# A change to a kernel

A Trainium2 kernel in raw Bass. Each change is traced through the code before it is run; then its result is given, and at the end why.

## The inputs

The reference program's inputs, by name, type and shape:

~~~text
x: float32 [16, 128, 256]
ctx_2048: float32 [16, 128, 256]
mask_BxS2_if1: int32 [16, 128]
L0_attn_W_to_kv: float32 [64, 256]
L0_attn_W_compress: float32 [32, 64]
L0_attn_ln_gamma: float32 [32]
L0_attn_ln_beta: float32 [32]
L0_attn_W_q_comp: float32 [32, 32]
L0_attn_W_kv_comp: float32 [64, 32]
L0_attn_W_comp2lat: float32 [64, 32]
L0_attn_W_out_res: float32 [256, 64]
L0_attn_b_out_res: float32 [256]
L0_xattn_w_q: float32 [256, 256]
L0_xattn_w_k: float32 [64, 256]
L0_xattn_w_v: float32 [64, 256]
L0_xattn_w_o: float32 [256, 256]
L0_xattn_b_o: float32 [256]
L0_ffn_gate_weight: float32 [32, 256]
L0_ffn_gate_up_proj: float32 [32, 192, 256]
L0_ffn_down_proj: float32 [32, 256, 96]
~~~

## The kernel

This version passes the check below. Parts that the changes do not touch are left out, as marked.

~~~python
import itertools
import concourse.bass as bass
from concourse import mybir
from contextlib import ExitStack
NB, P, D = 16, 128, 256
KC = D // P
NE, NI, TOP = 32, 96, 8
SENT = 7
NG, HG, HD = 8, 4, 8
GD = NG * HD
DL, DC = 64, 32
QR = GD // 2
CR = 3 * QR
KR = CR + 1
MR = KR + NG
BIG = 1e30
EPS = 1e-5
KEEP = 0.8
H = 64
VW = 66
VP = P + 16
NTOK = NB * P
SLOTS = NTOK // P
NFULL = NTOK * SENT // P
# ... lines 25 to 31 stand in the diff
NLATE = NBLK - NA
DUMMY = NE * (SLOTS + 1)
REG = SLOTS + 1
ROW = D + NE + TOP + 1
PITCH = 304
NRING = 5
# ... lines 38 to 44 stand in the diff
C1 = 3 * P + 4 * DC + NG
C2 = P + NE + NE + NFULL + SLOTS + NE + 4 + TOP + NB + 1
PERIOD = 18.74
AT = {
    "PE": {"r4": -3.9, "r6": 0.5, "r7": 3.5, "kv": 5.8, "r8": 6.8, "r9": 7.9, "r11": 9.9, "r12": 11.9, "kT": 11.0, "r13": 15.3,
           "wqs": 16, "r15": 18.5, "r16": 20.4, "r17": 23.7, "r17b": 25.7, "mx0": 27.1, "mx1": 27.7, "mx2": 28.4, "mx3": 29.2, "mx4": 30.1, "mx5": 31,
           "c": 32.9, "sm": 34.4, "s0": 34.5, "s1": 35.6, "s2": 36.1, "s3": 36.6, "s4": 36.8, "s5": 37.6, "pv0": 38.9, "pv1": 40.2,
           "vt": 43.5, "oT": 46.6, "wo": 50.8, "xT": 56.9, "lg": 58.0, "rk": 62.9, "la1": 74.5 + (SEEN - 1) * PERIOD,
           "la2": 80 + (SEEN - 1) * PERIOD, "la3": 86.2 + (SEEN - 1) * PERIOD},
    "ACT": {"mk": -7, "r7": 5.7, "kv": 6.3, "r8": 7.3, "r10": 8.2, "r11": 9.3, "r12": 12, "kT": 11.5, "r15": 18.9, "r16": 21.4,
           "r17": 24.6, "r17b": 26.4, "c": 33.8, "s0": 34.9, "s1": 36.4, "s2": 37, "s3": 37.6, "s4": 38.1, "s5": 39.4, "pv1": 41.8,
           "oT": 46.9, "xT": 57.8, "g1": 60.1},
    "DVE": {"r1": -17.3, "mi": -9.85, "r4": -3.1, "r5": -1.5, "r6": 1.1, "r7": 4.8, "mk": 6, "kv": 7.6, "r9": 8.6, "r10": 14.1, "r13": 16.1,
           "wqc": 17, "r16": 22.2, "mx0": 27.9, "mx1": 28.6, "mx2": 29.3, "mx3": 30.2, "mx4": 31, "mx5": 31.5,
            "vt": 43.5, "wo": 51.8, "n3": 55.7, "g1": 58.7, "g2": 60.6, "g3": 61.3, "g4": 61.5, "g5": 61.8, "g6": 62.1,
           "po": 62.9, "g7": 64, "g8": 73.7, "g9": 74.2, "g10": 75.2, "g11": 75.4, "g12": 75.6, "g13": 75.8, "la1": 77.4 + (SEEN - 1) * PERIOD,
           "la2": 83 + (SEEN - 1) * PERIOD, "la3": 86.5 + (SEEN - 1) * PERIOD},
    "POOL": {"r1": -12, "r4": -2.2, "r7": 3.9, "r13": 17.4, "kL": 29.5, "r17": 46.3, "wo": 51.5, "xT": 60, "sc0": 74.6, "sc1": 77.4, "sc2": 80.5,
           "sc3": 82.6, "sc4": 84.5, "sc5": 86.4, "sc6": 87.7},
    "SP": {"ldx": -6.0, "ldc": -2.0, "n3": 42.5, **{f"w{n}": 25.0 + 12.0 * n for n in range(10)}}}
ONCE = {"mi", "mk", "wqs", "wqc", "la1", "la2", "la3"} | {f"w{n}" for n in range(10)}
PAIR0, PAIR = 47.1, 3.2
SOON = {"g7": (0, -1.2, 0), **{f"g{n}": (-6, -10.6, -12.5) for n in range(8, 14)}, **{f"sc{k}": (-5, -9.26 + 1.1 * k - (0, 2.8, 5.9, 8, 9.9, 11.8, 13.1)[k], -11 + 1.1 * k - (0, 2.8, 5.9, 8, 9.9, 11.8, 13.1)[k]) for k in range(SENT)}}
END = {
    "PE": {"oT": 46.9, "wo": 50.1, "xT": 53.3, "lg": 56.5, "rk": 59.7},
    "ACT": {"oT": 47.3, "xT": 53.6, "g1": 57},
    "DVE": {"wo": 50.6, "n3": 52.2, "g1": 56.9, "g2": 57.9, "g3": 58, "g4": 58.1, "g5": 58.2, "po": 60.3, "g6": 61, "g7": 61.1},
    "POOL": {"r17": 28.5, "wo": 51.3}}
PAIRS = {
    "PE": {"T0": 41.5, "T1": 41.6, "G0": 45.2, **{f"P{q}": PAIR0 + PAIR * q for q in range(EARLY)}, "cn": 59.8, "pk": 63},
    "ACT": {"xt0": 42, "xt1": 42.1, "th0": 46.6, **{f"P{q}": PAIR0 + 0.4 + PAIR * q for q in range(EARLY)}},
    "DVE": {**{f"me{q}": PAIR0 - 2.7 + PAIR * q for q in range(EARLY + 1)}, "me0": 44.2, **{f"ab{q}": PAIR0 - 0.3 + PAIR * q for q in range(EARLY + 1)}, "ab0": 47,
            "cn": 60.5, "pl": 63.8},
    "POOL": {"st0": 56, "st1": 57.5, "st2": 59, "st3": 60.5, "st4": 65.2},
    "SP": {}}
def when(engine, step, at, b):
    if b == NB - 1 and step in END.get(engine, {}):
        at = END[engine][step]
    elif b >= SEEN and step in SOON:
        at += SOON[step][b - SEEN]
    return at + PERIOD * b
ORDER = {e: [(s, b) for _, s, b in sorted([(when(e, s, at, b), s, b) for s, at in steps.items() for b in range(NB) if s not in ONCE or b == 0]
                                          + [(at + PERIOD * (NB - 1), s, 0) for s, at in PAIRS[e].items()])] for e, steps in AT.items()}
ENDING = [(s, NB - 1) for s in ("oT", "wo", "xT", "lg", "rk")]
# ... lines 89 to 94 left out
def decoder_kernel(nc, x, xT, ctxT, maskT, wgu, wd, gateT, wtokv, wcompT, woutresT, wc2l, wqkv, gb, bout, bo,
# ... lines 96 to 98 left out
    with ExitStack() as ctx:
# ... lines 100 to 141 left out
        x2 = sb("x2", [P, NB, D])
        ctx_all = sb("ctx_all", [P, 2 * D])
        ctx_sb = [ctx_all[:, p * D:(p + 1) * D].rearrange("p (k n) -> p k n", k=KC) for p in range(2)]
        mcol = sb("mcol", [P, NB], i32)
        padcol = sb("padcol", [P, NB])
# ... lines 147 to 163 left out
        KA = [KA_all[:, p * NG * P:(p + 1) * NG * P].rearrange("p (g m) -> p g m", g=NG) for p in range(2)]
        va, vaL = two("va", [P, 2 * VP]), two("vaL", [P, 2 * VP])
        va_g = [v[:, :].rearrange("p (n w) -> p n w", n=2)[:, :, 0:P].rearrange("p n (k c) -> p n k c", c=32) for v in va]
        vaL_g = [v[:, :].rearrange("p (n w) -> p n w", n=2)[:, :, 0:P].rearrange("p n (i k c) -> p n i k c", k=2, c=32) for v in vaL]
        NM = sb("NM", [P, 4, 32])
        PT = sb("PT", [P, NG, HG, P])
        KL = sb("KL", [P, NG * H], f32r)
        VC = sb("VC", [P, 2, HG, P])
        rdx = two("rdx", [P, NG * HG])
        rowb = two("rowb", [P, PITCH])
        nlmax = [one(), one()]
        ev, mr1, mr2 = two("ev", [P, NE + TOP]), sb("mr1", [P, NE + TOP]), sb("mr2", [P, NE + TOP])
        e8, e7, kept, out8, e8k = (sb(n, [P, TOP]) for n in ("e8", "e7", "kept", "out8", "e8k"))
        tot, rtot, ksum, rk = (one() for _ in range(4))
        cum = [sb(f"cum{n}", [P, 2 * TOP]) for n in range(4)]
        M16, Msum = two("M16", [P, NE], bf16), two("Msum", [P, NE], bf16)
        ce0, pt = sb("ce0", [P, NE]), sb("pt", [P, NE])
        idx = two("idx", [P, TOP], i32)
        stack, seen4 = sb("stack", [P, 5 * NE], bf16), sb("seen4", [P, 4 * NE], bf16)
        cc, jnk = sb("cc", [P, 3]), con[:, P:P + 5 * SLOTS].rearrange("p (n s) -> p n s", n=5)
        ge, oh = con[:, P + 5 * SLOTS:P + 5 * SLOTS + NLATE], sb("oh", [P, NLATE])
        begun, old, whole, low, nmine, excl, incl, v2, vr, taken = (one() for _ in range(10))
        NPICK = 2 * NLATE
        pick, pickp = sb("pick", [P, NPICK]), sb("pickp", [P, NE])
        found = pool_a[:, 8 * PITCH:8 * PITCH + NPICK]
        tbl_i = sb("tbl_i", [P, PADS_AT + NE], i32)
        tbl_f, mine = sb("tbl_f", [P, NBLK]), sb("mine", [P, NBLK])
        pad = sb("pad", [P, PITCH])
        xblk = [u.rearrange("p (j d) -> p j d", j=2) for u in [pool_a[:, n * 2 * PITCH:(n + 1) * 2 * PITCH] for n in range(4)]
                + [u[:, :, :, :].rearrange("p a t c -> p (a t c)")[:, 0:2 * PITCH].bitcast(f32) for u in qN]]
        flat, room = PT[:, :, :, :].rearrange("p s h n -> p (s h n)"), iter(range(0, 4096, 2 * NI))
        def shared(n):
            return [flat[:, at:at + n] for at in (next(room) for _ in range(2))]
        dst_all = sb("dst_all", [P, 2 * NDST], i32)
        kjnk, ksl, dst = con[:, 3 * P - 4 * TOP:3 * P].rearrange("p (n k) -> p n k", n=4), two("ksl", [P, 2]), [dst_all[:, 2 * n:2 * n + 2] for n in range(NDST)]
        wjnk, wsl = con[:, 3 * P:3 * P + 4 * NE].rearrange("p (a e) -> p a e", a=4), two("wsl", [P, 2])
        th, av, hv = ([u.rearrange("p (j n) -> p j n", j=2) for u in shared(2 * NI)] for _ in range(3))
        xTb = [flat[:, at:at + 2 * D].rearrange("p (j d) -> p j d", j=2) for at in (1536, 2048)]
        yb = [flat[:, at:at + 2 * D].rearrange("p (j d) -> p j d", j=2) for at in (2560, 3072, 3584)] + [wq_sb[:, :, :], ctx_all[:, :].rearrange("p (j d) -> p j d", j=2), sb("yb5", [P, 2, D])[:, :, :]]
        hTb = [VC[0:NI, n, 0:2, :] for n in range(2)]
        spent = wgu_sb[:, :, :, :].rearrange("p k e n -> p (k e n)")
        NFIN = 5
        fin = [pool_a[:, 18 * D - SENT * D:]] + [u[:, 0:SENT * D].bitcast(f32) for u in (KA_all, Q2_all)] + [spent[:, n * SENT * D:(n + 1) * SENT * D] for n in range(2)]
# ... lines 207 to 213 stand in the diff
        END_PS = bank[7][:, :]
        def ring_bank(use, b):
            if (use, b) in ENDING:
                return END_PS
            return RING[TURN[use, b] % NRING]
        PER = dict(Q2=2, Q3c=2, qT=2, mx=6, rmax=6, s=6, e=6, pv=2, cu=4, gu=2, keep=2, mr1=2, e8=2, fsum=4)
        names = ("wsum w_tok w_first w_kv w_small w_more wgu wd setup_v setup_g setup_p folded zw "
                 "cen mv1 xeps c mvc rsc chat chatT chT qkv rc rsn qk v_sb qkT qkT_sb "
                 "ss smax p rden pT pT_sb oT oT_sb o1 x1 mv2 rs2 x1b x1nT x1nT_sb q qh ql qT Q2 "
                 "kv klo va vl kl kT KA pc tokrow pad padded "
                 "mx rmax cT Q3c s e pv vc vt rdx on oT2 oT2_sb wo x2 ve mv3 rs3 x2n "
                 "xT xT_sb lg nlmax eall e8 mr1 M16 rtot cu keep e8k mr2 ce0 rk ce rnk pt p8 idx ms "
                 "tab snap grp cums pick lists "
                 "XT xtc gu th av bv hT hts Y yc w k dst fsum fadd").split()
        S = {n: ctx.enter_context(nc.semaphore("s_" + n)) for n in names}
        def several(name, n):
            S[name] = [ctx.enter_context(nc.semaphore(f"s_{name}{k}")) for k in range(n)]
        for name, n in (("rest", 2), ("x_in", 2), ("xT_in", 2), ("ctx_in", 2), ("sc", 2), ("bl", FEED), ("pr", FEED), ("fin", NFIN), ("out", 4)):
            several(name, n)
        def nth(name, b, k=1):
            return b * PER.get(name, 1) + k
        def landed(b, n=1):
            return 16 * n * (b // 2 + 1)
        def stored(eng, q):
            eng.wait_ge(S["pr"][q % FEED], 32 * (q // FEED) + 16 * BLOCKS[q])
        block = ctx.enter_context(nc.Block())
        def schedule(engine, steps):
            for step, b in ORDER[engine]:
                steps[step](b)
        @block.sync
        def _(sp):
            def small(name, *loads):
                for dst, src in loads:
                    sp.dma_start(dst, src).then_inc(S[name], 16)
            def ldx_both(b):
                sp.dma_start(xin[b % 2][:, :], x[b]).then_inc(S["x_in"][b % 2], 16)
                sp.dma_start(xinT[b % 2].rearrange("p (k n) -> p k n", k=KC), xT[b]).then_inc(S["xT_in"][b % 2], 16)
            def ldx(b):
                if b >= 2:
                    sp.wait_ge(S["x1"], nth("x1", b - 2))
                if b != 1:
                    ldx_both(b)
                if b == 0:
# ... lines 257 to 291 left out
            sp.wait_ge(S["x1b"], NB)
            sp.wait_ge(S["x1nT"], NB)
            kept = []
            four, blk = [sp.alloc_register(f"four{n}") for n in range(4)], {}
            def load_four(at, most):
                sp.load(four, tbl_i[0:1, at:at + 4])
                return [sp.snap(r, min_val=0, max_val=most) for r in four]
            for q in range(NPAIR):
                if 2 * q == NA:
                    sp.wait_ge(S["lists"], 4)
                    sp.wait_ge(S["padded"], 16 * (NE + 1))
                    for p in range(2):
                        sp.wait_ge(S["sc"][p], 16 * SENT * NB // 2)
                if q % 2 == 0:
                    blk = load_four(ROWS_AT + 2 * q, NE * REG * P)
                if q == 4:
                    sp.wait_ge(S["qT"], nth("qT", NB - 1, 2))
# ... lines 309 to 319 left out
                if q - 11 in FETCH:
                    store(FETCH[q - 11])
                    kept.append(FETCH[q - 11])
            for b in range(NB):
                if b not in kept:
                    store(b)
            for n in range(4):
                sp.wait_ge(S["out"][n], 16 * NB // 4)
        @block.gpsimd
        def _(pool):
# ... lines 330 to 357 left out
            gp.memset(stack[:, 0:NE], 0.0).then_inc(S["setup_g"], 1)
# ... lines 359 to 362 left out
            gp.memset(Msum[1][:, :], 0.0).then_inc(S["setup_g"], 1)
# ... lines 364 to 394 left out
            def xT(b):
# ... lines 396 to 399 left out
                if b == 0:
                    gp.tensor_copy(pad[:, ROW - 1:ROW], tok8[:, NB:NB + 1]).then_inc(S["pad"], 1)
# ... lines 402 to 423 left out
        def _(act):
# ... lines 425 to 431 left out
            def mk(_):
                act.wait_ge(S["w_first"], 16)
                for p in range(2):
                    copy(Q2[p][CR:KR, :, :, :, :].rearrange("p f a h n -> p (f a h n)"), own8[CR:KR, 0:1].to_broadcast([1, 2 * HG * P]))
# ... lines 436 to 459 left out
            def r16(b):
                act.wait_ge(S["q"], nth("q", b))
                act.wait_ge(S["rs2"], nth("rs2", b))
                ac.activation(qN[b % 2][:, :, 0:2, :], R_PS[b % 2][:, 0:D].rearrange("p (a c) -> p a c", c=QR).unsqueeze(2).to_broadcast([P, HG * 2, 2, QR]),
# ... lines 464 to 471 left out
            def kv(b):
                o = ring_bank("kv", b)
                act.wait_ge(S["kv"], nth("kv", b))
                copy(kN3[b % 2][:, :, 0:3:2, :], o[:, 0:GD].rearrange("p (f c) -> p f c", f=2).unsqueeze(2).to_broadcast([P, 2, 2, QR]))
# ... lines 476 to 495 left out
            def c(b):
                act.wait_ge(S["cT"], nth("cT", b))
                for half in (1, 0):
                    for pair in range(2):
                        at = 32 * (2 * half + pair)
                        last = copy(Q2[b % 2][CR:MR, :, half, 2 * pair:2 * pair + 2, :].rearrange("p f h n -> p f (h n)"),
                                    ring_bank("c", b)[at:at + 1 + NG, 0:P].unsqueeze(1).to_broadcast([1 + NG, 2, P]))
# ... lines 503 to 505 left out
                    act.wait_ge(S["s"], nth("s", b, i + 1))
                    if b > 0 and i % 3 == 0:
                        act.wait_ge(S["pv"], nth("pv", b - 1, i // 3 + 1))
                    ac.activation(PT[:, i, :, :].rearrange("p h n -> p (h n)"), ring_bank(f"s{i}", b)[:, :], ACT.Exp,
                                  scale=float(HD) ** -0.5).then_inc(S["e"], 1)
                return f
            def pv(b):
                act.wait_ge(S["pv"], nth("pv", b, 2))
                if b >= 2:
                    act.wait_ge(S["vt"], nth("vt", b - 2))
                copy(VC[:, b % 2, :, :].rearrange("p h n -> p (h n)"), V_PS[:, :]).then_inc(S["vc"], 1)
            def oT_(b):
                act.wait_ge(S["oT2"], nth("oT2", b))
                copy(oT2[b % 2][:, :], ring_bank("oT", b)[:, 0:D]).then_inc(S["oT2_sb"], 1)
            def xT(b):
                act.wait_ge(S["xT"], nth("xT", b))
                copy(xTs[b % 2][:, :], ring_bank("xT", b)[:, 0:D]).then_inc(S["xT_sb"], 1)
            def g1(b):
                if b == 0:
                    act.wait_ge(S["setup_g"], 19)
                act.wait_ge(S["nlmax"], nth("nlmax", b))
                ac.activation(ev[b % 2][:, 0:NE], ring_bank("lg", b)[:, 0:NE], ACT.Exp, bias=nlmax[b % 2][:, :]).then_inc(S["eall"], 1)
            def xt(q):
                act.wait_ge(S["XT"], nth("XT", q))
                if q >= 2:
                    act.wait_ge(S["gu"], nth("gu", q - 2, 2))
                copy(xTb[q % 2][:, 0:BLOCKS[q], :], XT_PS[q % 2][:, 0:BLOCKS[q] * D].rearrange("p (j d) -> p j d", d=D)).then_inc(S["xtc"], 1)
            def tanh(q):
                act.wait_ge(S["gu"], nth("gu", q, BLOCKS[q]))
                if q >= 2:
                    act.wait_ge(S["av"], nth("av", q - 2))
                ac.activation(th[q % 2][:, 0:BLOCKS[q], :], GU_PS[q % 2][:, 0:4 * NI].rearrange("p (j n) -> p j n", j=2)[:, 0:BLOCKS[q], 0:NI], ACT.Tanh, scale=0.5).then_inc(S["th"], 1)
            def hts(q):
                act.wait_ge(S["hT"], nth("hT", q))
                if q >= 2:
                    act.wait_ge(S["Y"], nth("Y", q - 2))
                copy(hTb[q % 2][:, 0:BLOCKS[q], :], HT_PS[q][0:NI, 0:BLOCKS[q] * P].rearrange("p (j n) -> p j n", n=P)).then_inc(S["hts"], 1)
            def yc(q):
                act.wait_ge(S["Y"], nth("Y", q))
                if q >= FEED:
                    stored(act, q - FEED)
                copy(yb[q % FEED][:, 0:BLOCKS[q], :], Y_PS[q % 2][:, 0:BLOCKS[q] * D].rearrange("p (j d) -> p j d", d=D)).then_inc(S["yc"], 1)
            def fetch(b):
                epoch = sum(last < b for last in EPOCH)
# ... lines 550 to 565 stand in the diff
                if q + 1 < NPAIR:
                    tanh(q + 1)
                if q > 0:
                    yc(q - 1)
                hts(q)
                if q - 1 in FETCH:
                    fetch(FETCH[q - 1])
            schedule("ACT", {"xt0": lambda _: xt(0), "xt1": lambda _: xt(1), "th0": lambda _: tanh(0), **{f"P{q}": lambda _, q=q: pair(q) for q in range(EARLY)},
                      "mk": mk, "r7": r7, "r8": r8, "r10": r10, "r11": r11, "r12": r12, "r15": r15, "r16": r16, "r17": q_rows(0), "r17b": q_rows(1),
                      "kv": kv, "kT": kT, "c": c, **{f"s{i}": s_(i) for i in range(6)}, "pv1": pv,
                      "oT": oT_, "xT": xT, "g1": g1})
            for q in range(EARLY, NPAIR):
# ... lines 578 to 584 stand in the diff
            v = nc.vector
            def stats(ln, src, sm, b):
                v.bn_stats(st[ln][b % 2][:, :], src)
                dve.drain()
                v.bn_aggr(mv[ln][b % 2][:, :], st[ln][b % 2][:, :]).then_inc(S[sm], 1)
            def normal(ln, o, src, b):
                return v.tensor_scalar(o, src, mv[ln][b % 2][:, 0:1], rstd[ln][b % 2][:, :], ALU.subtract, ALU.mult)
            dve.wait_ge(S["w_tok"], 2 * 16)
            v.reduce_sum(l_sum, l_tokv, AX).then_inc(S["cen"], 1)
            dve.wait_ge(S["cen"], 1)
            v.scalar_tensor_tensor(l_cent, l_sum.to_broadcast([DL, D]), -1.0 / D, l_tokv, ALU.mult, ALU.add).then_inc(S["cen"], 1)
            def mi(_):
                dve.wait_ge(S["w_small"], 5 * 16)
                v.tensor_tensor(l_outres, l_outres, l_tokv, ALU.add).then_inc(S["setup_v"], 1)
                dve.wait_ge(S["w_first"], 16)
                v.tensor_scalar(nident[:, :], ident, -BIG, None, ALU.mult).then_inc(S["setup_v"], 1)
                v.tensor_copy(identr[:, :], ident).then_inc(S["setup_v"], 1)
                v.tensor_copy(causalr[:, :], causal).then_inc(S["setup_v"], 1)
                v.tensor_copy(causTr[:, :], causalT)
                for p in range(2):
                    v.tensor_scalar(kN[p][:, :, KR:MR], ident[:, 0:2 * NG].rearrange("p (f g) -> p f g", f=2), 0.0, 1.0, ALU.mult, ALU.add)
                v.tensor_copy(causHr[0:H, :], causal[0:H, 0:H])
                v.tensor_copy(causHr[H:P, :], causal[H:P, H:P])
                v.tensor_copy(causLr[0:H, :], causalT[0:H, 0:H])
                v.tensor_copy(causLr[H:P, :], causalT[H:P, H:P]).then_inc(S["setup_v"], 1)
            def mk(_):
                dve.wait_ge(S["w_kv"], 2 * 16)
                v.tensor_scalar(padcol[:, :], mcol[:, :], 0.0, -BIG, ALU.is_equal, ALU.mult).then_inc(S["pc"], 1)
            def r1(b):
                dve.wait_ge(S["x_in"][b % 2], landed(b))
                stats("ln1", xin[b % 2][:, :], "mv1", b)
            def r4(b):
                dve.wait_ge(S["c"], nth("c", b))
                stats("lnc", R_PS[b % 2][:, 0:DC], "mvc", b)
            def r5(b):
                dve.wait_ge(S["rsc"], nth("rsc", b))
                normal("lnc", chat[b % 2][:, :], R_PS[b % 2][:, 0:DC], b).then_inc(S["chat"], 1)
            def r6(b):
                if b == 0:
                    dve.wait_ge(S["setup_g"], 6)
                dve.wait_ge(S["chatT"], nth("chatT", b))
                v.tensor_scalar(chT[b % 2][0:DC, :], R_PS[b % 2][0:DC, 0:P], gb_sb[:, 0:1], gb_sb[:, 1:2], ALU.mult, ALU.add).then_inc(S["chT"], 1)
            def r7(b):
                dve.wait_ge(S["qkv"], nth("qkv", b))
# ... lines 629 to 644 left out
            def wq_centred(_):
                dve.wait_ge(S["wsum"], 1)
                v.scalar_tensor_tensor(wq_sb[:, :, :], V_PS[:, 0:D].unsqueeze(1).to_broadcast([P, KC, D]), -1.0 / D, wq_sb[:, :, :], ALU.mult, ALU.add).then_inc(S["wsum"], 1)
# ... lines 648 to 651 left out
            def kv(b):
# ... lines 653 to 655 left out
                v.tensor_copy(kN[b % 2][:, :, CR:KR], padcol[:, b:b + 1].unsqueeze(1).to_broadcast([P, 2, 1]))
# ... lines 657 to 673 left out
            def on(b):
                heads = ring_bank("vt", b)[:, :].rearrange("p (h s c) -> p s h c", h=HG, s=NG)
                rd = rdx[b % 2][:, :].rearrange("p (s h) -> p s h", h=HG).unsqueeze(3)
# ... lines 677 to 679 left out
                v.tensor_tensor(o_nat[b % 2][:, :].rearrange("p (s h d) -> p s h d", s=NG, h=HG), heads[:, :, :, 0:HD],
                                rd.to_broadcast([P, NG, HG, HD]), ALU.mult).then_inc(S["on"], 1)
            def wo_(b):
                dve.wait_ge(S["wo"], nth("wo", b))
                dve.wait_ge(S["x1b"], nth("x1b", b))
                v.tensor_tensor(x2[:, b, :], ring_bank("wo", b)[:, 0:D], x2[:, b, :], ALU.add).then_inc(S["x2"], 1)
                dve.wait_ge(S["x2"], nth("x2", b))
                stats("ln3", x2[:, b, :], "mv3", b)
            def n3(b):
                dve.wait_ge(S["rs3"], nth("rs3", b))
                if b >= 2:
                    dve.wait_ge(S["sc"][b % 2], landed(b - 2, SENT))
                normal("ln3", rowb[b % 2][:, 0:D], x2[:, b, :], b).then_inc(S["x2n"], 1)
            def g1(b):
                if b == 0:
                    dve.wait_ge(S["w_more"], 5 * 16)
                    v.tensor_copy(strict16[:, :], strict).then_inc(S["setup_v"], 1)
                    v.tensor_copy(base16[:, :], base).then_inc(S["setup_v"], 1)
                dve.wait_ge(S["lg"], nth("lg", b))
                v.tensor_reduce(nlmax[b % 2][:, :], ring_bank("lg", b)[:, 0:NE], AX, ALU.max, negate=True).then_inc(S["nlmax"], 1)
            def g2(b):
                dve.wait_ge(S["eall"], nth("eall", b))
                v.max(e8[:, :], ev[b % 2][:, 0:NE]).then_inc(S["e8"], 1)
                dve.wait_ge(S["e8"], nth("e8", b, 1))
                if b == 0:
                    dve.wait_ge(S["setup_g"], 25)
                v.tensor_copy(e7[:, 0:SENT], e8[:, 0:SENT]).then_inc(S["e8"], 1)
            def g3(b):
                dve.wait_ge(S["e8"], nth("e8", b, 2))
                v.match_replace(mr1[:, :], e7[:, :], ev[b % 2][:, :], -9.0).then_inc(S["mr1"], 1)
                v.reduce_sum(tot[:, :], e8[:, :], AX).then_inc(S["mr1"], 1)
            def g4(b):
                dve.wait_ge(S["mr1"], nth("mr1", b, 1))
                v.tensor_scalar(M16[b % 2][:, :], mr1[:, 0:NE], -7.0, None, ALU.is_lt).then_inc(S["M16"], 1)
                dve.wait_ge(S["mr1"], nth("mr1", b, 2))
                v.reciprocal(rtot[:, :], tot[:, :]).then_inc(S["rtot"], 1)
            def g5(b):
                dve.wait_ge(S["rtot"], nth("rtot", b))
                v.tensor_scalar(cum[0][:, TOP:], e8[:, :], rtot[:, :], None, ALU.mult).then_inc(S["cu"], 1)
                dve.wait_ge(S["M16"], nth("M16", b))
                if b == SEEN:
                    dve.wait_ge(S["tab"], 1)
                v.tensor_tensor(Msum[b % 2][:, :], Msum[(b + 1) % 2][:, :], M16[b % 2][:, :], ALU.add).then_inc(S["ms"], 1)
                if b in EPOCH or b + 1 == SEEN:
# ... lines 724 to 730 stand in the diff
            def sums(n):
                def f(b):
                    by = 2 ** n
                    dve.wait_ge(S["cu"], nth("cu", b, n + 1))
                    v.tensor_tensor(cum[n + 1][:, TOP:], cum[n][:, TOP:], cum[n][:, TOP - by:2 * TOP - by], ALU.add).then_inc(S["cu"], 1)
                return f
            def g9(b):
                dve.wait_ge(S["cu"], nth("cu", b, 4))
                v.scalar_tensor_tensor(kept[:, :], cum[3][:, TOP - 1:2 * TOP - 1], KEEP, e8[:, :], ALU.is_lt, ALU.mult,
                                       accum_out=ksum[:, :]).then_inc(S["keep"], 1)
                v.tensor_scalar(out8[:, :], cum[3][:, TOP - 1:2 * TOP - 1], KEEP, -5.0, ALU.is_ge, ALU.mult).then_inc(S["keep"], 1)
            def g10(b):
                dve.wait_ge(S["keep"], nth("keep", b, 2))
                v.tensor_tensor(e8k[:, :], out8[:, :], kept[:, :], ALU.add).then_inc(S["e8k"], 1)
                v.reciprocal(rk[:, :], ksum[:, :]).then_inc(S["rk"], 1)
            def g11(b):
                dve.wait_ge(S["e8k"], nth("e8k", b))
                v.match_replace(mr2[:, :], e8k[:, :], ev[b % 2][:, :], -9.0).then_inc(S["mr2"], 1)
            def g12(b):
                dve.wait_ge(S["mr2"], nth("mr2", b))
                v.scalar_tensor_tensor(ce0[:, :], mr2[:, 0:NE], -7.0, ev[b % 2][:, 0:NE], ALU.is_lt, ALU.mult).then_inc(S["ce0"], 1)
            def g13(b):
                dve.wait_ge(S["ce0"], nth("ce0", b))
                dve.wait_ge(S["rk"], nth("rk", b))
                v.tensor_scalar(rowb[b % 2][:, D:D + NE], ce0[:, :], rk[:, :], 0.5, ALU.mult, ALU.mult).then_inc(S["ce"], 1)
            def po(b):
                dve.wait_ge(S["rnk"], nth("rnk", b))
                if b == NB - 1:
                    dve.wait_ge(S["tab"], 4)
                v.tensor_tensor(pt[:, :], ring_bank("rk", b)[:, 0:NE], M16[b % 2][:, :], ALU.mult).then_inc(S["pt"], 1)
                dve.wait_ge(S["pt"], nth("pt", b))
                v.max(rowb[b % 2][:, D + NE:D + NE + TOP], pt[:, :]).then_inc(S["p8"], 1)
                dve.wait_ge(S["p8"], nth("p8", b))
                v.tensor_scalar(idx[b % 2][:, :], rowb[b % 2][:, D + NE:D + NE + TOP], -1.0, None, ALU.add).then_inc(S["idx"], 1)
            def blocks_up_to(o, n, col):
                v.scalar_tensor_tensor(jnk[:, n, :], iota_s, cc[:, col:col + 1], ones[:, 0:SLOTS], ALU.is_le, ALU.mult, accum_out=o[:, :]).then_inc(S["grp"], 1)
            def chosen(n):
                v.tensor_scalar(ge[:, 0:n], iota_i[:, 0:n], excl[:, :], None, ALU.is_ge).then_inc(S["cums"], 1)
            def picked(n):
                v.tensor_scalar(pick[:, 0:n], oh[:, 0:n], ecol, None, ALU.mult).then_inc(S["pick"], 1)
                v.scalar_tensor_tensor(pick[:, n:2 * n], iota_i[:, 0:n], v2[:, :], oh[:, 0:n], ALU.add, ALU.mult).then_inc(S["pick"], 1)
            def listed(a, n, f):
                v.tensor_copy(tbl_i[:, a:a + n], f[:, 0:n])
# ... lines 774 to 803 left out
            def late_read(q):
# ... lines 805 to 808 left out
                elif q == LATE[1]:
# ... lines 810 to 812 left out
            def late_list(q):
                if q == LATE[0]:
                    dve.wait_ge(S["cums"], 6)
                    dve.wait_ge(S["grp"], 13)
                    v.tensor_tensor(incl[:, :], excl[:, :], nmine[:, :], ALU.add).then_inc(S["cums"], 1)
                    v.scalar_tensor_tensor(v2[:, :], low[:, :], eblk, excl[:, :], ALU.add, ALU.subtract).then_inc(S["cums"], 1)
                    chosen(NLATE)
                    dve.wait_ge(S["cums"], 9)
                    v.scalar_tensor_tensor(oh[:, :], iota_i[:, 0:NLATE], incl[:, :], ge[:, :], ALU.is_lt, ALU.mult).then_inc(S["cums"], 1)
                    dve.wait_ge(S["cums"], 10)
                    picked(NLATE)
                elif q == LATE[1]:
                    dve.wait_ge(S["cums"], 11)
                    listed(NA, NLATE, found)
            def meta(q):
                if q == 0:
                    dve.wait_ge(S["lists"], 2)
                dve.wait_ge(S["bl"][q % FEED], 32 * (q // FEED) + 16 * BLOCKS[q])
                if 2 * q == NA:
                    dve.wait_ge(S["lists"], 5)
                if q >= 2:
                    dve.wait_ge(S["bv"], nth("bv", q - 2))
                for j in range(BLOCKS[q]):
                    i = 2 * q + j
                    last = v.scalar_tensor_tensor(wjnk[:, 2 * (q % 2) + j, :], iota_e, tbl_f[:, i:i + 1], xblk[q % FEED][:, j, D:D + NE], ALU.is_equal, ALU.mult,
                                                  accum_out=wsl[q % 2][:, j:j + 1])
                last.then_inc(S["w"], 1)
                for j in range(BLOCKS[q]):
                    i = 2 * q + j
                    last = v.scalar_tensor_tensor(kjnk[:, 2 * (q % 2) + j, :], xblk[q % FEED][:, j, D + NE:D + NE + TOP], mine[:, i:i + 1], iota_k, ALU.is_equal, ALU.mult,
                                                  accum_out=ksl[q % 2][:, j:j + 1])
                last.then_inc(S["k"], 1)
                dve.wait_ge(S["k"], nth("k", q))
                if q >= NDST:
                    stored(dve, q - NDST)
                v.tensor_tensor(dst[q % NDST][:, 0:BLOCKS[q]], ksl[q % 2][:, 0:BLOCKS[q]], xblk[q % FEED][:, 0:BLOCKS[q], ROW - 1], ALU.add).then_inc(S["dst"], 1)
            def ab(q):
                halves = GU_PS[q % 2][:, 0:4 * NI].rearrange("p (j n) -> p j n", j=2)
                dve.wait_ge(S["th"], nth("th", q))
                v.scalar_tensor_tensor(av[q % 2][:, 0:BLOCKS[q], :], th[q % 2][:, 0:BLOCKS[q], :], 1.0, halves[:, 0:BLOCKS[q], 0:NI], ALU.add, ALU.mult).then_inc(S["av"], 1)
                dve.wait_ge(S["av"], nth("av", q))
                dve.wait_ge(S["w"], nth("w", q))
                if q >= 2:
                    dve.wait_ge(S["hT"], nth("hT", q - 2))
                for j in range(BLOCKS[q]):
                    last = v.scalar_tensor_tensor(hv[q % 2][:, j, :], av[q % 2][:, j, :], wsl[q % 2][:, j:j + 1], halves[:, j, NI:2 * NI], ALU.mult, ALU.mult)
# ... lines 859 to 865 stand in the diff
            def other_sums(b):
                f = fin[place(b)]
                if b >= 4:
                    dve.wait_ge(S["out"][b % 4], 16 * (b // 4))
                dve.wait_ge(S["fsum"], nth("fsum", b, 2))
                v.tensor_tensor(total[b % 4], two_rows[:, 0:D], two_rows[:, D:], ALU.add).then_inc(S["fsum"], 1)
                dve.wait_ge(S["fsum"], nth("fsum", b, 3))
                v.tensor_tensor(total[b % 4], total[b % 4], f[:, 6 * D:], ALU.add).then_inc(S["fsum"], 1)
                dve.wait_ge(S["fsum"], nth("fsum", b, 4))
                v.tensor_tensor(total[b % 4], total[b % 4], x2[:, b, :], ALU.add).then_inc(S["fadd"], 1)
            def cn(_):
                dve.wait_ge(S["tab"], 4)
                v.tensor_scalar(cc[:, 0:2], END_PS[:, 64:66], float(P - 1), None, ALU.add).then_inc(S["grp"], 1)
                dve.wait_ge(S["grp"], 8)
                v.tensor_tensor(vr[:, :], cc[:, 0:1], erow, ALU.add).then_inc(S["grp"], 1)
                blocks_up_to(begun, 3, 0)
                blocks_up_to(old, 4, 1)
                dve.wait_ge(S["grp"], 11)
                v.tensor_scalar(pickp[:, :], diag, vr[:, :], None, ALU.mult).then_inc(S["pick"], 1)
                v.scalar_tensor_tensor(nmine[:, :], begun[:, :], old[:, :], taken[:, :], ALU.subtract, ALU.subtract).then_inc(S["grp"], 1)
                v.tensor_tensor(low[:, :], old[:, :], taken[:, :], ALU.add).then_inc(S["grp"], 1)
            def pl(_):
                dve.wait_ge(S["tab"], 5)
                v.tensor_copy(tbl_i[:, PADS_AT:], END_PS[:, 96:96 + NE]).then_inc(S["lists"], 1)
            schedule("DVE", {"la1": la1, "la2": la2, "la3": la3, "mi": mi, "mk": mk, "r1": r1, "r4": r4, "r5": r5, "r6": r6, "r7": r7, "r9": r9, "r10": r10, "r13": r13, "wqc": wq_centred, "r16": r16,
                      "kv": kv, **{f"mx{u}": mx(u) for u in range(6)}, "vt": on, "wo": wo_, "n3": n3,
                      "g1": g1, "g2": g2, "g3": g3, "g4": g4, "g5": g5, **{f"g{6 + n}": sums(n) for n in range(3)}, "g9": g9, "g10": g10, "g11": g11,
# ... lines 893 to 899 stand in the diff
                v.tensor_tensor(two_rows[:, 0:D], two_rows[:, 0:D], two_rows[:, D:], ALU.add).then_inc(S["fsum"], 1)
                dve.wait_ge(S["fsum"], so_far + 2)
# ... lines 902 to 908 stand in the diff
                dve.wait_ge(S["fsum"], so_far + 5)
                v.tensor_tensor(total[b % 4], total[b % 4], f[:, 6 * D:], ALU.add).then_inc(S["fadd"], 1)
            summed = []
            for q in range(EARLY, NPAIR):
                if EARLY < q + 1 < NPAIR:
                    meta(q + 1)
                if EARLY < q + 1 < NPAIR:
                    ab(q + 1)
                late_read(q)
                late_list(q)
                if q - 3 in FETCH:
                    first_sums(FETCH[q - 3])
                if q - 4 in FETCH:
# ... lines 922 to 931 stand in the diff
            t = nc.tensor
            pe.wait_ge(S["cen"], 2)
            for k in range(KC):
                last = t.matmul(V_PS[:, k * DC:(k + 1) * DC], l_cent[:, k * P:(k + 1) * P], l_comp, start=True, stop=True)
            last.then_inc(S["setup_p"], 1)
            def halves(o, src):
                for k in range(KC):
                    last = t.transpose(o[:, k * P:(k + 1) * P], src[:, k * P:(k + 1) * P], ident)
                return last
            def product(o, xT, w):
                for k in range(KC):
                    last = t.matmul(o, xT[:, k * P:(k + 1) * P], w[:, k, :], start=k == 0, stop=k == KC - 1)
                return last
            def ring(use, b):
                if (use, b) in ENDING:
                    if use == "oT":
                        vacated(4)
                    return END_PS
                n = TURN[use, b]
                if n >= NRING:
                    step, of = USES[n - NRING]
                    name, k = READ[step]
                    pe.wait_ge(S[name], nth(name, of, k))
                return RING[n % NRING]
            def r4(b):
                if b == 0:
                    pe.wait_ge(S["folded"], 1)
                elif b >= 2:
                    pe.wait_ge(S["Q2"], nth("Q2", b - 2, 2))
                pe.wait_ge(S["xT_in"][b % 2], landed(b))
                product(R_PS[b % 2][:, 0:DC], xinT[b % 2], wc).then_inc(S["c"], 1)
                if b == 0:
                    pe.wait_ge(S["setup_v"], 5)
                    t.matmul(V_PS[0:DC, 0:D], l_c2l, l_outres, start=True, stop=True).then_inc(S["setup_p"], 1)
            def r6(b):
                if b == 0:
                    pe.wait_ge(S["w_first"], 16)
                pe.wait_ge(S["chat"], nth("chat", b))
                t.transpose(R_PS[b % 2][0:DC, 0:P], chat[b % 2][:, :], ident).then_inc(S["chatT"], 1)
            def r7(b):
                if b == 0:
                    pe.wait_ge(S["w_small"], 5 * 16)
                pe.wait_ge(S["chT"], nth("chT", b))
                t.matmul(R_PS[b % 2][:, 0:5 * DC], chT[b % 2][:, :], wqkv_sb[:, :], start=True, stop=True).then_inc(S["qkv"], 1)
# ... lines 976 to 1035 left out
            def mx(u):
# ... lines 1037 to 1039 left out
                def f(b):
# ... lines 1041 to 1045 left out
                    if pair < 2:
                        t.matmul(o[:, :], queries(b, 1, pair), keys.rearrange("p g m -> p (g m)"), start=True, stop=False)
                        last = t.matmul(o[:, :].rearrange("p (g m) -> p g m", g=HG)[:, :, H:], nident[:, :], causHr[:, :].unsqueeze(1).to_broadcast([P, HG, H]),
                                        start=False, stop=True)
                    else:
                        t.matmul(o[:, :].rearrange("p (a m) -> p a m", m=H), nident[:, :], causHr[:, :].unsqueeze(1).to_broadcast([P, 2 * HG, H]),
# ... lines 1052 to 1060 left out
            def masked(i, b):
                o = ring(f"s{i}", b)
                later = causTr[:, H:] if i % 3 < 2 else causLr[:, :]
                t.matmul(o[:, :].rearrange("p (a n) -> p a n", n=H), nident[:, :], later.unsqueeze(1).to_broadcast([P, 2 * HG, H]),
# ... lines 1065 to 1128 left out
            def rk_(b):
# ... lines 1130 to 1137 left out
                t.matmul(o[:, 0:NE], ones16[:, :], Msum[(b + 1) % 2][:, :], start=False, stop=False)
                t.matmul(o[:, 0:NE], ones16[:, :], base16[:, :], start=False, stop=True).then_inc(S["rnk"], 1)
            def counts(o):
                t.matmul(o[:, 0:1], stack[:, NE:], ones16[:, 0:1], start=True, stop=True)
                return t.matmul(o[:, 1:2], stack[:, 0:4 * NE], ones16[:, 0:1], start=True, stop=True)
            def la1(_):
                o = ring("la1", 0)
                pe.wait_ge(S["snap"], 3)
# ... lines 1146 to 1172 left out
            def late(q):
# ... lines 1174 to 1177 left out
                elif q == LATE[1]:
# ... lines 1179 to 1188 left out
            def gu(q, j):
                i = 2 * q + j
                if j == 0:
# ... lines 1192 to 1194 left out
                    elif q == 0:
                        pe.wait_ge(S["vc"], nth("vc", NB - 1))
# ... lines 1197 to 1202 left out
            def hT_(q):
# ... lines 1204 to 1206 left out
                elif q <= EARLY + 1:
                    pe.wait_ge(S["hts"], nth("hts", q - 1))
                elif q == EARLY + 2:
# ... lines 1210 to 1237 left out
            def cn(_):
                pe.wait_ge(S["snap"], 5)
# ... lines 1240 to 1258 left out
def shape_constants(np):
# ... lines 1260 to 1286 left out
    d[:, at + 4 + TOP:] = (np.arange(NB + 1)[None, :] * P + p[:, None]) * SENT
    return c, d
def kernel(**inputs):
# ... lines 1290 to 1301 left out
    arrays = {
        "x": a["x"],
        "xT": a["x"].transpose(0, 2, 1).reshape(NB, KC, P, P).transpose(0, 2, 1, 3),
        "ctxT": a["ctx_2048"].transpose(0, 2, 1).reshape(NB, KC, P, P).transpose(0, 2, 1, 3),
# ... lines 1306 to 1314 left out
        "gb": np.stack([a["L0_attn_ln_gamma"], a["L0_attn_ln_beta"]], 1),
# ... lines 1316 to 1326 left out
    out = nc.dram_tensor("out_d", (NB, P, D), mb.dt.float32, kind="ExternalOutput").ap()
# ... lines 1328 to 1330 left out
~~~

## The check

Each version is built for the chip and then run in the instruction-level simulator with its race detector on. The run must end, and the outputs must be finite and agree with the reference within bounds. A version can fail by a data race, a semaphore race, a deadlock, NaN or inf, wrong values, a read of memory that it has not written, or a refusal by the build. The simulator fills memory that was never written with NaN and refuses most reads of bytes that still belong to an earlier tile.

## Change 1, to the kernel above

~~~diff
--- before.py
+++ after.py
@@ -25,7 +25,8 @@
 NBLK = NFULL + NE
 NPAIR = NBLK // 2
 BLOCKS = [2] * (NPAIR - 1) + [1]
-EPOCH = (5, 10, 13, 15)
+EPOCH = (8, 12, 14, 15)
+LASTS = 1
 SEEN = 13
 NA = 56
 EARLY = 5
@@ -38,7 +39,7 @@
 PADS = {q: range(4 * (q - 10) // 2, 4 * (q - 10) // 2 + 4) for q in range(10, 26, 2)}
 ROWS_AT, PADS_AT = 144, 288
 DONE = [(max(NA + NE, SENT * (last + 1) + NE) + 1) // 2 for last in EPOCH]
-FETCH = {**{45 + 2 * b: b for b in range(6)}, **{57 + 2 * b: 6 + b for b in range(5)}, **{67 + 2 * b: 11 + b for b in range(3)}}
+FETCH = {**{49 + 3 * b // 2: b for b in range(9)}, **{63 + 3 * b // 2: 9 + b for b in range(4)}, **{70 + b: 13 + b for b in range(2)}}
 LATE = (6, 8)
 FEED = 6
 NDST = 8
@@ -207,7 +208,7 @@
         total = [wo_sb[:, 0, :], wo_sb[:, 1, :]] + [VC[:, n, 2:4, :].rearrange("p h n -> p (h n)") for n in range(2)]
         two_rows = sb("two_rows", [P, 2 * D])[:, :]
         def place(b):
-            return b % 3 if b < NB - 2 else 3 + b - (NB - 2)
+            return b % 3 if b < NB - LASTS else 3 + b - (NB - LASTS)
         bank = [ctx.enter_context(nc.psum_tensor(f"bank{n}", [P, 512], f32)) for n in range(8)]
         R_PS, V_PS, RING = bank[0:2], bank[2], bank[3:8]
         XT_PS, GU_PS, HT_PS, Y_PS = bank[0:2], bank[2:4], [bank[4 if q <= EARLY or q % 2 == 0 else 7] for q in range(NPAIR)], bank[5:7]
@@ -550,16 +551,16 @@
                 if b == 0 or EPOCH[epoch - 1] == b - 1:
                     for q in range(DONE[epoch] - FEED, DONE[epoch]):
                         stored(act, q)
-                if 3 <= b < NB - 2:
+                if 3 <= b < NB - LASTS:
                     act.wait_ge(S["fsum"], nth("fsum", b - 3, 4))
-                elif b >= NB - 2:
+                elif b >= NB - LASTS:
                     act.wait_ge(S["Y"], nth("Y", NPAIR - 1))
                 part = parts[b * P * SENT:(b + 1) * P * SENT, :].rearrange("(p k) d -> p (k d)", k=SENT)
-                if b < NB - 2:
+                if b < NB - LASTS:
                     act.dma_start(fin[place(b)], part).then_inc(S["fin"][place(b)], 16)
                 else:
                     act.dma_start(fin[place(b)][:, 0:4 * D], part[:, 0:4 * D]).then_inc(S["fin"][place(b)], 16)
-                    act.dma_start(fin[place(b)][:, 4 * D:], part[:, 4 * D:]).then_inc(S["rest"][b - (NB - 2)], 16)
+                    act.dma_start(fin[place(b)][:, 4 * D:], part[:, 4 * D:]).then_inc(S["rest"][b - (NB - LASTS)], 16)
             def pair(q):
                 if q + 2 < NPAIR:
                     xt(q + 2)
@@ -578,7 +579,7 @@
                 pair(q)
             yc(NPAIR - 1)
             fetch(FETCH[NPAIR - 1])
-            for b in range(NB - 2, NB):
+            for b in range(NB - LASTS, NB):
                 fetch(b)
         @block.vector
         def _(dve):
@@ -724,7 +725,7 @@
                     dve.wait_ge(S["ms"], nth("ms", b))
                     if b + 1 == SEEN:
                         v.tensor_copy(seen4[:, :].rearrange("p (k e) -> p k e", k=4), Msum[b % 2][:, :].unsqueeze(1).to_broadcast([P, 4, NE]))
-                        v.tensor_copy(stack[:, 3 * NE:].rearrange("p (k e) -> p k e", k=2), Msum[b % 2][:, :].unsqueeze(1).to_broadcast([P, 2, NE])).then_inc(S["snap"], 1)
+                        v.tensor_copy(stack[:, 2 * NE:].rearrange("p (k e) -> p k e", k=3), Msum[b % 2][:, :].unsqueeze(1).to_broadcast([P, 3, NE])).then_inc(S["snap"], 2)
                     else:
                         g = EPOCH.index(b)
                         v.tensor_copy(stack[:, (g + 1) * NE:(g + 2) * NE], Msum[b % 2][:, :]).then_inc(S["snap"], 1)
@@ -859,7 +860,7 @@
                 last.then_inc(S["bv"], 1)
             def first_sums(b):
                 f = fin[place(b)]
-                dve.wait_ge(S["fin"][place(b)], 16 * (b // 3 + 1 if b < NB - 2 else 1))
+                dve.wait_ge(S["fin"][place(b)], 16 * (b // 3 + 1 if b < NB - LASTS else 1))
                 v.tensor_tensor(two_rows, f[:, 0:2 * D], f[:, 2 * D:4 * D], ALU.add).then_inc(S["fsum"], 1)
                 dve.wait_ge(S["fsum"], nth("fsum", b, 1))
                 v.tensor_tensor(two_rows, two_rows, f[:, 4 * D:6 * D], ALU.add).then_inc(S["fsum"], 1)
@@ -893,7 +894,7 @@
                       "g12": g12, "g13": g13, "po": po, "cn": cn, "pl": pl,
                              **{f"me{q}": lambda _, q=q: meta(q) for q in range(EARLY + 1)}, **{f"ab{q}": lambda _, q=q: ab(q) for q in range(EARLY + 1)}})
             def last_sums(b):
-                f, so_far = fin[place(b)], nth("fsum", NB - 2, 5 * (b - (NB - 2)))
+                f, so_far = fin[place(b)], nth("fsum", NB - LASTS, 5 * (b - (NB - LASTS)))
                 dve.wait_ge(S["fin"][place(b)], 16)
                 v.tensor_tensor(two_rows, f[:, 0:2 * D], f[:, 2 * D:4 * D], ALU.add).then_inc(S["fsum"], 1)
                 dve.wait_ge(S["fsum"], so_far + 1)
@@ -902,7 +903,7 @@
                 dve.wait_ge(S["out"][b % 4], 16 * (b // 4))
                 v.tensor_tensor(total[b % 4], two_rows[:, 0:D], x2[:, b, :], ALU.add).then_inc(S["fsum"], 1)
                 dve.wait_ge(S["fsum"], so_far + 3)
-                dve.wait_ge(S["rest"][b - (NB - 2)], 16)
+                dve.wait_ge(S["rest"][b - (NB - LASTS)], 16)
                 v.tensor_tensor(total[b % 4], total[b % 4], f[:, 4 * D:5 * D], ALU.add).then_inc(S["fsum"], 1)
                 dve.wait_ge(S["fsum"], so_far + 4)
                 v.tensor_tensor(total[b % 4], total[b % 4], f[:, 5 * D:6 * D], ALU.add).then_inc(S["fsum"], 1)
@@ -922,10 +923,10 @@
                     other_sums(FETCH[q - 4])
                     summed.append(FETCH[q - 4])
             for b in range(NB):
-                if b not in summed and b < NB - 2:
+                if b not in summed and b < NB - LASTS:
                     first_sums(b)
                     other_sums(b)
-            for b in range(NB - 2, NB):
+            for b in range(NB - LASTS, NB):
                 last_sums(b)
         @block.tensor
         def _(pe):
~~~

### Trace

1. The hunks in order.
- Constants: `EPOCH` becomes (8, 12, 14, 15) and `LASTS = 1` is new. `DONE` follows from `EPOCH`.
- `FETCH`: new keys for partial-sum loads, now covering b = 0..14.
- `place`: touches the `fin` buffers through `LASTS`.
- `fetch`: the `fsum`, `Y`, `fin` and `rest` waits and increments use `LASTS`. The tail loop fetches only b = 15.
- `g5`: `stack[:, 2*NE:]` gets three copies, and `snap` rises by 2 at b = 12.
- `first_sums`, `last_sums` and the DVE tail loops use `LASTS`, touching `fin`, `fsum`, `rest`, `two_rows` and `total`.

2. Derived numbers. NTOK = 2048, NFULL = 112, NBLK = 144, NPAIR = 72. `DONE` is (max(88, 7*(last+1)+32)+1)//2. Last = 8 gives 48, 12 gives 62, 14 gives 69 and 15 gives 72. `FETCH` keys are 49, 50, 52, 53, 55, 56, 58, 59, 61 for b = 0..8, then 63, 64, 66, 67 for b = 9..12, then 70, 71 for b = 13, 14. The key NPAIR-1 = 71 exists, so `FETCH[NPAIR - 1]` is 14 and the tail adds 15. All 16 are fetched once.

3. Is each epoch's fetch late enough? ACT runs `fetch(FETCH[q - 1])` in `pair(q)`.
- b = 0 is fetched in pair 50, after `stored` for 42..47; `yc(47)` was issued in pair 48.
- b = 9 has `EPOCH[0] == 8`, so in pair 64 it waits for 56..61.
- b = 13 has `EPOCH[1] == 12`, so in pair 71 it waits for 63..68, and `yc(68)` was in pair 69.
- b = 15 has `EPOCH[2] == 14`, so it waits for 66..71.

None of these waits names a pair whose `yc` ACT has yet to issue. The list code that fixes which blocks belong to which epoch is left out.

4. Is `snap` still consistent? Formerly b = 5, 10, 12, 13, 15 each gave one: 1, 2, 3, 4, 5. Now b = 8 gives 1, b = 12 takes the `b + 1 == SEEN` branch and gives 2 at once (3), b = 14 gives 4 and b = 15 gives 5. `la1` waits for `snap` 3 and `cn` for 5, so both thresholds keep their meaning. Stack slot 1 comes from b = 8, slots 2 to 4 from b = 12, slot 3 again from b = 14 (g = 2) and slot 4 from b = 15. Could b = 14 overwrite slot 3 under the PE read? `g5` at b = 13 has already waited for `tab` 1. The lines incrementing `tab` are left out, so only the wait itself is seen. The width fits: `stack` is 5*NE, and the slice 2*NE: holds exactly 3*NE, bf16 to bf16.

5. `place` and `fin`. For b < 15, `place` is b % 3, and b = 15 gives 3. `NFIN` is 5, so indices 0..3 exist and `fin[4]` is merely unused. Loads on fin[2] are b = 2, 5, 8, 11, 14; `first_sums(14)` waits for 16*5 = 80, which matches five loads. `rest[0]` receives 16 once, from b = 15, and `last_sums` waits for it at index 0. `so_far` is nth("fsum", 15, 0) = 60, which equals fifteen tiles of four increments.

6. ACT waits for reuse: `fetch(b)` needs `fsum` at (b-3)*4+4. The sums of b-3 are issued at DVE iteration K(b-3)+4, where K is the key, and that iteration first needs `tanh` of pair K(b-3)+5, issued by ACT in pair K(b-3)+4. ACT blocks in pair K(b)+1, after its `tanh`. So K(b) - K(b-3) must be at least 3. The values are 53-49 = 4, 55-50 = 5, 56-52 = 4, 70-64 = 6, 71-66 = 5. By key spacing alone this reuse wait does not close a cycle.

7. The consumer side with the new spacing. The DVE loop runs, per q:
`if q - 3 in FETCH: first_sums(FETCH[q - 3])`, then
`if q - 4 in FETCH: other_sums(FETCH[q - 4])`.
With the old keys 45, 47, 49 and so on, `first_sums(b)` fell on K+3, `other_sums(b)` on K+4 and the next `first_sums` on K+5 or later. The halves never interleaved. The new keys contain neighbours: 3*0//2 = 0 and 3*1//2 = 1, hence 49 and 50. Does the next tile's first half now precede the previous tile's second half?

8. By hand. At q = 52, q-3 = 49 is in `FETCH`, so `first_sums(0)` waits for fin[0] at 16 and issues the first add (`fsum` 1). It waits for nth("fsum", 0, 1) = 1, then issues the second add (`fsum` 2). q-4 = 48 is absent.
At q = 53, q-3 = 50 gives b = 1, so `first_sums(1)` comes first. fin[1] was loaded in ACT pair 51 without an `fsum` wait, since b < 3, so `wait_ge(S["fin"][1], 16)` passes. The first add overwrites `two_rows` and raises `fsum` to 3. Next comes `dve.wait_ge(S["fsum"], nth("fsum", b, 1))`, which is 1*4+1 = 5.

9. Can anything bring `fsum` from 3 to 5? The printed increments are all in `first_sums`, `other_sums` and `last_sums`, on DVE. The two missing ones belong to `other_sums(0)`, which stands later in the same q = 53 iteration behind this wait. DVE's own instruction stream therefore cannot reach them. ACT only waits on `fsum`. The wait is never met, on any schedule.

10. Consequences. ACT's `fetch(3)` in pair 54 needs `fsum` 4 and also stalls. DVE issues no more `ab`, so PE stops for lack of `hv`, and SP waits for stores. Even without the hang, the partial sum of tile 0 in `two_rows` has been overwritten by tile 1.

11. Might a race be reported earlier? The first add of `first_sums(1)` writes `two_rows` with no direct wait on `fsum` 2. Between it and the second add of tile 0 lie `meta(54)`, with its `k` wait, and `ab(54)`, with its `av` wait. Both increments come from later DVE instructions. The Trainium skill describes the Vector queue as strict FIFO, and says a semaphore increment attached to an engine instruction fires on that instruction's completion. Their completion therefore follows the earlier add, and a race report here is unlikely. Adds of tile 0 and tile 1 read different `fin` buffers.

12. Weighing. The epoch, snapshot and `LASTS` edits are consistent as far as printed. The adjacent `FETCH` keys put `first_sums(1)` before `other_sums(0)`, and DVE then waits for `fsum` 5 at a count of 3. That is certain, while a same-engine race on `two_rows` is only a faint possibility. The forecast is a deadlock in DVE iteration q = 53.

Verdict before the run: it deadlocks (chance of passing: 3 in 100).

### Result

The version deadlocked.

~~~text
DeadlockException: Deadlock detected!
simulate(): machine quiescent with 9 timeline(s) still parked — deadlock:
  Core 0: DVE waits for an instruction of its own.
  Core 0: DVE is stuck at I-7616 (TensorTensor, kernel.py:866): s_fsum (Sem219) is 3 and must be >= 5. DVE I-7616 (TensorTensor, kernel.py:866) would add 1, but DVE is stuck at it; 61 more instructions would add to it.
  Core 0: PL is stuck at I-2951 (EventSemaphore, just before kernel.py:418): s_yc (Sem215) is 54 and must be >= 55. ACT I-4794 (Activation, kernel.py:430) would add 1, but comes 6 instructions after I-4785, where ACT is stuck; 17 more instructions would add to it.
  Core 0: PE is stuck at I-14605 (EventSemaphore, just before kernel.py:1218): s_bv (Sem211) is 55 and must be >= 56. DVE I-7638 (TensorScalarPtr, kernel.py:859) would add 1, but comes 14 instructions after I-7616, where DVE is stuck; 16 more instructions would add to it.
  Core 0: SP is stuck at I-1452 (DMACopy, kernel.py:288): s_fadd (Sem220) is 0 and must be >= 1. DVE I-7622 (TensorTensor, kernel.py:876) would add 1, but comes 3 instructions after I-7616, where DVE is stuck; 15 more instructions would add to it.
  Core 0: ACT is stuck at I-4785 (DMACopy, kernel.py:560): s_fsum (Sem219) is 3 and must be >= 4. DVE I-7616 (TensorTensor, kernel.py:866) would add 1, but DVE is stuck at it; 61 more instructions would add to it.
~~~

## Trying a fix

Step 9 found it: DVE stands at line 866, in `first_sums(1)`, with `s_fsum` at 3 and 5 required; both missing increments sit in `other_sums(0)`, later in that iteration. A repair must finish the older tile first, which also protects `two_rows`; swapping the calls keeps the new `FETCH` keys.

~~~diff
--- before.py
+++ after.py
@@ -918,9 +918,9 @@
                 late_read(q)
                 late_list(q)
-                if q - 3 in FETCH:
-                    first_sums(FETCH[q - 3])
                 if q - 4 in FETCH:
                     other_sums(FETCH[q - 4])
                     summed.append(FETCH[q - 4])
+                if q - 3 in FETCH:
+                    first_sums(FETCH[q - 3])
             for b in range(NB):
                 if b not in summed and b < NB - LASTS:
~~~

At q = 53 `other_sums(0)` raises `fsum` to 4 and waits for it before `first_sums(1)` overwrites `two_rows`; the wait for 5 then follows its own add. At q = 59 `other_sums(4)` needs the store of tile 0, which SP issues in its iteration 60. SP had already reached that store in the failed run, so no cycle is expected there. The remaining risk is the epoch handling in left-out list code, which the deadlock may have hidden. Chance of passing: 86 in 100.

The patched version passed the check.

The run confirms the order: with the older tile finished first, the check passes; the patched version was not run on a chip. The patch cures the fault and keeps the whole change, including the denser `FETCH`. That a repair must finish the older tile first holds only while both tiles share `two_rows` or the one `fsum` count. That SP's parked line is the store of tile 0 rests partly on the left-out body of `store`. One place remains for later keys: a key of 68 would begin a tile at q = 71, and the tail loop would call `first_sums` on it again.

## Why change 1 failed

The deciding rule is program order against a counted wait, and it comes from the code: an increment that stands behind a wait in the same engine's stream cannot satisfy that wait.

The same two `if` statements stand in the first passing kernel. Keys at least 2 apart protected them: `other_sums(b)` at K+4 always preceded the next `first_sums` at K+5 or later.

A chip would hang too. By the printed code, only DVE increments `fsum`, so the wait cannot be met.

The trace in hindsight. The forecast before the first run was right, and steps 7 to 9 decided it. The value of `s_bv` fits `ab(54)` being the last one issued. The result confirms step 10's stall of ACT, and no race was reported before the hang, as step 11 expected. Steps 3 and 4 rested partly on left-out lines, for the block lists and the `tab` increments. The patched version keeps the epoch, `snap` and `LASTS` edits, so the check accepts them together with the new order.

To carry over. When a schedule table that triggers two-stage work is made denser, run the stages of neighbouring entries by hand. If the later entry's first stage overwrites a buffer that the earlier entry's second stage still needs, or waits for a count that includes that second stage's increments, then the earlier entry's second stage must come first on that engine.
